# A change to a kernel

A Trainium2 kernel in Tile for eight cores. Each change is traced through the code before it is run; then its result is given, and at the end why.

## The inputs

From the reference program:

~~~python
kernel_name = 'mk_flamingo_gated_d1_seqx_r8_868bf6'
~~~

The reference program's inputs, by name, type and shape, before any split over the cores:

~~~text
x: bfloat16 [4, 256, 256]
ctx_512: bfloat16 [4, 256, 64]
g_xattn: bfloat16 [1]
g_ffn: bfloat16 [1]
L0_xattn_W_k: bfloat16 [64, 64]
L0_xattn_b_k: bfloat16 [64]
L0_xattn_ln_gamma: bfloat16 [256]
L0_xattn_ln_beta: bfloat16 [256]
L0_ffn_router_w: bfloat16 [256, 8]
L0_ffn_w1: bfloat16 [8, 256, 1024]
L0_ffn_w2: bfloat16 [8, 512, 256]
L0_ffn_w_gate: bfloat16 [256, 1024]
L0_ffn_w_up: bfloat16 [256, 1024]
L0_ffn_w_down: bfloat16 [1024, 256]
~~~

## The kernel

This version passes the check below.

~~~python
import struct
import concourse.bass as bass
import concourse.tile as tile
from concourse import mybir
from concourse.libnrt import PhysicalAddress, get_dma_mask_from_physical, logical_to_physical_core_id
BF = mybir.dt.bfloat16
F32 = mybir.dt.float32
I32 = mybir.dt.int32
ACT = mybir.ActivationFunctionType
ALU = mybir.AluOpType
AX = mybir.AxisListType
ENG = mybir.EngineType
C = 96
def input_shard_spec():
    batch = ("core_a", "core_b")
    return {
        "x": (batch, None, None),
        "ctx_512": (batch, None, None),
        "L0_ffn_w1": ("hbm", None, None),
        "L0_ffn_w2": ("hbm", None, None),
        "L0_ffn_w_gate": (None, "hbm"),
        "L0_ffn_w_up": (None, "hbm"),
        "L0_ffn_w_down": ("hbm", None),
    }
def kernel(tc, ins, outs):
    nc = tc.nc
    out = outs[0]
    with (
        tc.sbuf_pool(name="cst", bufs=1) as cst,
        tc.sbuf_pool(name="wk", bufs=2) as wk,
        tc.psum_pool(name="ps", bufs=1) as ps,
        tc.manual_schedule(engines={ENG.Activation, ENG.DVE, ENG.PE, ENG.Pool}),
    ):
        V, S, PE, GP = nc.vector, nc.scalar, nc.tensor, nc.gpsimd
        def sbt(name, shape, dt=F32):
            return cst.tile(shape, dt, name=name)
        def pst(tag, shape, dt=F32, bufs=2):
            return ps.tile(shape, dt, tag=tag, name="p" + tag, bufs=bufs)
        ctx_sb = sbt("ctx_sb", [128, 2, 64], BF)
        x_sb = [sbt(f"x_sb{t}", [128, 256], BF) for t in range(2)]
        wk_sb = sbt("wk_sb", [64, 64], BF)
        gam = sbt("gam", [128, 256], BF)
        bet = sbt("bet", [128, 256], BF)
        rw = sbt("rw", [128, 2, 8], BF)
        gx = sbt("gx", [128, 1], BF)
        gf = sbt("gf", [128, 1], BF)
        wg = sbt("wg", [128, 2, 512], BF)
        wu = sbt("wu", [128, 2, 512], BF)
        wd = sbt("wd", [128, 4, 256], BF)
        w1 = [sbt(f"w1_{e}", [128, 2, 1024], BF) for e in range(4)]
        w2 = [sbt(f"w2_{e}", [128, 4, 256], BF) for e in range(4)]
        nc.sync.dma_start(out=ctx_sb[:], in_=ins["ctx_512"][0].rearrange("(t p) d -> p t d", p=128))
        GP.dma_start(out=wk_sb[:], in_=ins["L0_xattn_W_k"][:, :])
        for t in range(2):
            nc.sync.dma_start(out=x_sb[t][:], in_=ins["x"][0, t * 128:t * 128 + 128, :])
        nc.sync.dma_start(out=gam[:], in_=ins["L0_xattn_ln_gamma"][:].unsqueeze(0).to_broadcast([128, 256]))
        nc.sync.dma_start(out=gx[:], in_=ins["g_xattn"][:].unsqueeze(0).to_broadcast([128, 1]))
        nc.sync.dma_start(out=bet[:], in_=ins["L0_xattn_ln_beta"][:].unsqueeze(0).to_broadcast([128, 256]))
        nc.sync.dma_start(out=gf[:], in_=ins["g_ffn"][:].unsqueeze(0).to_broadcast([128, 1]))
        nc.sync.dma_start(out=wg[:], in_=ins["L0_ffn_w_gate"].rearrange("(k p) f -> p k f", p=128))
        nc.sync.dma_start(out=wu[:], in_=ins["L0_ffn_w_up"].rearrange("(k p) f -> p k f", p=128))
        for e in range(4):
            nc.sync.dma_start(out=w1[e][:], in_=ins["L0_ffn_w1"][e].rearrange("(k p) f -> p k f", p=128))
            nc.sync.dma_start(out=w2[e][:], in_=ins["L0_ffn_w2"][e].rearrange("(k p) f -> p k f", p=128))
            if e == 0:
                nc.sync.dma_start(out=wd[:], in_=ins["L0_ffn_w_down"].rearrange("(k p) f -> p k f", p=128))
        cm = sbt("cm", [128, 128], BF)
        idb = sbt("idb", [128, 128], BF)
        idh = sbt("idh", [128, 128], BF)
        tri = sbt("tri", [128, 128], BF)
        ones = sbt("ones", [128, 512], BF)
        one = ones[:, 0:128]
        iot = sbt("iot", [128, C], BF)
        e5 = sbt("e5", [128, 1])
        V.memset(e5[:], 1e-5)
        S.preload_act_table_set("natural_log_exp_and_others")
        V.memset(idb[:], 0.0)
        V.memset(cm[:], 1.0 / 256)
        GP.affine_select(out=idb[:], in_=idb[:], pattern=[[-1, 128]], base=0, channel_multiplier=1, compare_op=ALU.not_equal, fill=1.0)
        V.memset(ones[:], 1.0)
        V.tensor_scalar(idh[:], idb[:], 0.5, None, ALU.mult)
        par = GP.partition_id() % 2
        GP.dma_start(out=rw[:, :, 0:4], in_=ins["L0_ffn_router_w"][:, bass.ds(par * 4, 4)].rearrange("(k p) e -> p k e", p=128))
        GP.dma_start(out=rw[:, :, 4:8], in_=ins["L0_ffn_router_w"][:, bass.ds(4 - par * 4, 4)].rearrange("(k p) e -> p k e", p=128))
        GP.affine_select(out=tri[:], in_=one, pattern=[[1, 128]], base=0, channel_multiplier=-1, compare_op=ALU.is_gt, fill=0.0)
        GP.iota(iot[:], pattern=[[1, C]], base=0, channel_multiplier=0, allow_small_or_imprecise_dtypes=True)
        def pair(name, w, dt=F32):
            return sbt(name, [128, 2, w], dt)
        s6, mv, cx, nm1, xc = pair("s6", 6), pair("mv", 2), pair("cx", 1), pair("nm1", 1), pair("xc", 256)
        sq, v, lv, q = pair("sq", 256, BF), pair("v", 1), pair("lv", 1), pair("q", 1)
        L, nm, ex, sm = pair("L", 256), pair("nm", 1), pair("ex", 256, BF), pair("sm", 1)
        rs, rt, x1c, lx = pair("rs", 1), pair("rt", 1), pair("x1c", 256, BF), pair("lx", 8)
        hn = [sbt(f"hn{t}", [128, 256], BF) for t in range(2)]
        v2, r2 = pair("v2", 1), pair("r2", 1)
        drt, eT = pair("drt", 128, BF), [sbt(f"eT{t}", [128, 2, 128], BF) for t in range(2)]
        l, m8, mk, mb, pm = pair("l", 8), pair("m8", 8), pair("mk", 4, BF), pair("mb", 4), pair("pm", 4, BF)
        av, dl, th, mh, g2 = pair("av", 1), pair("dl", 4), pair("th", 4), pair("mh", 4), pair("g2", 4, BF)
        hT = sbt("hT", [128, 2, 256], BF)
        xT = sbt("xT", [128, 2, 256], BF)
        cT = sbt("cT", [64, 256], BF)
        cc_sb = sbt("cc_sb", [128, 2, 64], BF)
        G = sbt("G", [64, 64], BF)
        M1 = sbt("M1", [128, 256], BF)
        Mg = sbt("Mg", [128, 256], BF)
        uT = [sbt(f"uT{t}", [128, 128], BF) for t in range(2)]
        cs = sbt("cs", [128, 8])
        eg, eg1, er, tgx, tgf = (sbt(n, [128, 1]) for n in ("eg", "eg1", "er", "tgx", "tgf"))
        cf = sbt("cf", [1, 1])
        part = [sbt(f"part{t}", [128, 256], BF) for t in range(2)]
        every = sbt("every", [128, 4, 512], BF)
        o_sb = [sbt(f"o_sb{t}", [128, 256], BF) for t in range(2)]
        op = [ps.tile([128, 256], F32, name=f"op{t}") for t in range(2)]
        def warm(n, w=512):
            for _ in range(n):
                PE.matmul(dmy[:, 0:w], lhsT=one, rhs=ones[:, 0:w], start=True, stop=True, skip_group_check=True)
        for z in (M1, Mg, *uT):
            V.memset(z[64:128, :], 0.0)
        pmn = pst("u", [128, 65])
        for k in range(2):
            PE.matmul(pmn[:, 0:64], lhsT=cm[:], rhs=ctx_sb[:, k, :], start=(k == 0), stop=(k == 1))
        for k in range(2):
            PE.matmul(pmn[0:64, 64:65], lhsT=ctx_sb[:, k, :], rhs=cm[:, 0:1], start=(k == 0), stop=(k == 1))
        pcT = pst("g", [64, 256], BF)
        for k in range(2):
            PE.transpose(pcT[:, k * 128:k * 128 + 128], ctx_sb[:, k, :], idb[:])
        V.tensor_tensor(cc_sb[:], ctx_sb[:], pmn[:, 0:64].unsqueeze(1).to_broadcast([128, 2, 64]), ALU.subtract)
        V.tensor_scalar(cT[:], pcT[:], pmn[0:64, 64:65], None, ALU.subtract)
        px = [pst("s", [128, 2, 128], BF) for t in range(2)]
        for t in range(2):
            for k in range(2):
                PE.transpose(px[t][:, k, :], x_sb[t][:, k * 128:k * 128 + 128], idb[:])
            S.copy(xT[:, :, t * 128:t * 128 + 128], px[t][:])
            if t == 0:
                pG = pst("g", [64, 64])
                PE.matmul(pG[:], lhsT=wk_sb[:], rhs=wk_sb[:], start=True, stop=True)
                V.tensor_copy(G[:], pG[:])
            V.bn_stats(s6[:, t, :], x_sb[t][:])
        pu = [pst("u", [64, 128]) for t in range(2)]
        pM = pst("g", [64, 256])
        def u_T(t):
            for k in range(2):
                PE.matmul(pu[t][:], lhsT=cc_sb[:, k, :], rhs=xT[:, k, t * 128:t * 128 + 128], start=(k == 0), stop=(k == 1))
            V.tensor_copy(uT[t][0:64, :], pu[t][:])
        PE.matmul(pM[:], lhsT=G[:], rhs=cT[:], start=True, stop=True)
        u_T(0)
        S.copy(M1[0:64, :], pM[:])
        S.activation(eg[:], gx[:], ACT.Exp, scale=2.0)
        sM = [pst("s", [128, 256]) for t in range(2)]
        sG = [pst("g", [128, 256]) for t in range(2)]
        u_T(1)
        for t in range(2):
            V.bn_aggr(mv[:, t, :], s6[:, t, :])
        V.tensor_scalar(cx[:], mv[:, :, 1:2], 1e-5, 256e-6, ALU.add, ALU.mult)
        V.tensor_tensor(Mg[0:64, :], pM[:], gam[0:64, :], ALU.mult)
        for t in range(2):
            PE.matmul(sM[t][:], lhsT=uT[t][:], rhs=M1[:], start=True, stop=True)
        for t in range(2):
            PE.matmul(op[t][:], lhsT=idh[:], rhs=x_sb[t][:], start=True, stop=False, skip_group_check=True)
        for t in range(2):
            PE.matmul(sG[t][:], lhsT=uT[t][:], rhs=Mg[:], start=True, stop=True)
        dmy = pst("u", [128, 512])
        V.tensor_scalar(eg1[:], eg[:], 1.0, None, ALU.add)
        V.reciprocal(er[:], eg1[:])
        V.tensor_scalar(tgx[:], er[:], -2.0, 1.0, ALU.mult, ALU.add)
        V.scalar_tensor_tensor(nm1[:], tgx[:].unsqueeze(1).to_broadcast([128, 2, 1]), -1.0 / 256, mv[:, :, 0:1], ALU.mult, ALU.subtract)
        for t in range(2):
            GP.tensor_scalar(xc[:, t, :], x_sb[t][:], nm1[:, t, :], 1.0, ALU.add, ALU.mult)
        for t in range(2):
            S.activation(sq[:, t, :], sM[t][:], ACT.Square, scale=1.0 / 16, accum_out=v[:, t, :])
            S.activation(lv[:, t, :], v[:, t, :], ACT.Ln, bias=cx[:, t, :])
            S.activation(q[:, t, :], lv[:, t, :], ACT.Exp, scale=-0.5)
        warm(3)
        plg = pst("s", [128, 64])
        plx = pst("u", [128, 24])
        for t in range(2):
            V.scalar_tensor_tensor(L[:, t, :], sG[t][:], q[:, t, :], bet[:], ALU.mult, ALU.add)
            V.tensor_reduce(nm[:, t, :], L[:, t, :], axis=AX.X, op=ALU.max, negate=True)
            S.activation(ex[:, t, :], L[:, t, :], ACT.Exp, bias=nm[:, t, :], accum_out=sm[:, t, :])
        warm(1, 384)
        peT = [pst("g", [128, 2, 128], BF) for t in range(2)]
        for t in range(2):
            for k in range(2):
                PE.transpose(peT[t][:, k, :], ex[:, t, k * 128:k * 128 + 128], idb[:])
            warm(1)
            if t == 0:
                S.copy(eT[0][:], peT[0][:])
                for k in range(2):
                    PE.matmul(plx[:, 0:8], lhsT=one, rhs=rw[:, k, :], start=(k == 0), stop=(k == 1))
                for t_ in range(2):
                    for k in range(2):
                        PE.matmul(plx[:, 8 + 8 * t_:16 + 8 * t_], lhsT=xT[:, k, t_ * 128:t_ * 128 + 128], rhs=rw[:, k, :], start=(k == 0), stop=(k == 1))
        for t in range(2):
            V.reciprocal(rs[:, t, :], sm[:, t, :])
            if t == 1:
                V.tensor_copy(cs[:], plx[:, 0:8])
            V.tensor_tensor(rt[:, t, :], tgx[:], rs[:, t, :], ALU.mult)
            if t == 1:
                V.tensor_copy(eT[1][:], peT[1][:])
            V.scalar_tensor_tensor(x1c[:, t, :], ex[:, t, :], rt[:, t, :], xc[:, t, :], ALU.mult, ALU.add)
            S.activation(sq[:, t, :], x1c[:, t, :], ACT.Square, scale=1.0 / 16, accum_out=v2[:, t, :])
            S.activation(lv[:, t, :], v2[:, t, :], ACT.Ln, bias=e5[:])
            S.activation(r2[:, t, :], lv[:, t, :], ACT.Exp, scale=-0.5)
        def ex_rw(t):
            for k in range(2):
                PE.matmul(plg[:, 24 + 8 * t:32 + 8 * t], lhsT=eT[t][:, k, :], rhs=rw[:, k, :], start=(k == 0), stop=(k == 1))
        ex_rw(0)
        ph = pst("s", [128, 2, 2, 128], BF)
        def h_n(t):
            GP.tensor_scalar(drt[:, t, :], idh[:], 0.0, rt[:, t, :], ALU.add, ALU.mult)
            V.tensor_scalar(hn[t][:], x1c[:, t, :], r2[:, t, :], None, ALU.mult)
        def h_T(t):
            for k in range(2):
                PE.transpose(ph[:, t, k, :], hn[t][:, k * 128:k * 128 + 128], idb[:])
            V.tensor_copy(hT[:, :, t * 128:t * 128 + 128], ph[:, t, :, :])
        def l_x(t):
            V.scalar_tensor_tensor(lx[:, t, :], cs[:], nm1[:, t, :], plx[:, 8 + 8 * t:16 + 8 * t], ALU.mult, ALU.add)
        l_x(0)
        h_n(0)
        l_x(1)
        ex_rw(1)
        warm(3)
        for t in range(2):
            V.scalar_tensor_tensor(l[:, t, :], plg[:, 24 + 8 * t:32 + 8 * t], rt[:, t, :], lx[:, t, :], ALU.mult, ALU.add)
        h_T(0)
        warm(1)
        h_n(1)
        for t in range(2):
            V.max(m8[:, t, :], l[:, t, :])
        V.tensor_tensor(av[:], m8[:, :, 0:1], m8[:, :, 1:2], ALU.add)
        V.tensor_tensor(mk[:], l[:, :, 0:4], m8[:, :, 1:2].to_broadcast([128, 2, 4]), ALU.is_ge)
        V.scalar_tensor_tensor(dl[:], av[:].to_broadcast([128, 2, 4]), -0.5, l[:, :, 0:4], ALU.mult, ALU.add)
        V.tensor_scalar(mb[:], mk[:], -512.0, 512.0, ALU.mult, ALU.add)
        S.preload_act_table_set("silu_and_others")
        sel = [[sbt(f"sel{t}{h}", [128, 2, C], BF) for h in range(2)] for t in range(2)]
        selg = [sbt(f"selg{t}", [128, 4, C], BF) for t in range(2)]
        hs = [sbt(f"hs{h}", [128, 2, 2 * C], BF) for h in range(2)]
        st = [sbt(f"st{t}", [C, 4, 128], BF) for t in range(2)]
        bc = [128, 2, C]
        def select(eng, t, h, io):
            return eng.tensor_tensor(sel[t][h][:], io[:].unsqueeze(1).to_broadcast(bc), pm[:, t, 2 * h:2 * h + 2].unsqueeze(2).to_broadcast(bc), ALU.is_equal)
        def weigh(eng, t, h):
            return eng.tensor_tensor(selg[t][:, 2 * h:2 * h + 2, :], sel[t][h][:], g2[:, t, 2 * h:2 * h + 2].unsqueeze(2).to_broadcast(bc), ALU.mult)
        pgs, pus = [], []
        def shared_up(c, t, half):
            if t == 0 and half == 0:
                pgs.append(pst("g", [128, 2, 256]))
                pus.append(pst("u", [128, 2, 256]))
            pp, w = ((pgs, wg), (pus, wu))[half]
            for f in range(2):
                cc = (c * 2 + f) * 128
                for k in range(2):
                    PE.matmul(pp[c][:, f, t * 128:t * 128 + 128], lhsT=w[:, k, cc:cc + 128], rhs=hT[:, k, t * 128:t * 128 + 128], start=(k == 0), stop=(k == 1))
        def shared_act(c):
            sg = wk.tile([128, 2, 256], BF, name="sg")
            S.activation(sg[:], pgs[c][:], ACT.Silu)
            return sg
        def shared_mul(sg, pu):
            ac = wk.tile([128, 2, 256], BF, name="ac")
            V.scalar_tensor_tensor(ac[:], sg[:], tgf[:], pu[:], ALU.mult, ALU.mult)
            return ac
        def attention(t):
            PE.matmul(op[t][:], lhsT=drt[:, t, :], rhs=ex[:, t, :], start=False, stop=False, skip_group_check=True)
        def shared_down(c, ac, fs_=(0, 1), ts=(0, 1)):
            for f in fs_:
                for t in ts:
                    PE.matmul(op[t][:], lhsT=ac[:, f, t * 128:t * 128 + 128], rhs=wd[:, c * 2 + f, :], start=False, stop=False, skip_group_check=True)
        def expert_up(e, hs):
            pg = pst("g", [128, 4, C])
            pu = pst("u", [128, 4, C])
            for (pp, o) in ((pg, 0), (pu, 512)):
                for f in range(4):
                    for k in range(2):
                        PE.matmul(pp[:, f, :], lhsT=w1[e][:, k, o + f * 128:o + f * 128 + 128], rhs=hs[:, k, e % 2 * C:e % 2 * C + C], start=(k == 0), stop=(k == 1))
            sg = wk.tile([128, 4, C], BF, name="esg")
            S.activation(sg[:], pg[:], ACT.Silu)
            ac = wk.tile([128, 4, C], BF, name="eac")
            V.tensor_tensor(ac[:], sg[:], pu[:], ALU.mult)
            return ac
        def expert_down(e, ac):
            p = pst("s", [C, 256])
            for f in range(4):
                PE.matmul(p[:], lhsT=ac[:, f, :], rhs=w2[e][:, f, :], start=(f == 0), stop=(f == 3))
            y = sbt(f"y{e}", [C, 256], BF)
            (S.copy if e % 2 == 1 else V.tensor_copy)(y[:], p[:])
            return y
        def scatter(e, t):
            PE.matmul(op[t][:], lhsT=st[t][:, e, :], rhs=y[e][:], start=False, stop=(e == 3), skip_group_check=True)
        shared_up(0, 0, 0)
        shared_up(0, 0, 1)
        h_T(1)
        shared_up(1, 0, 0)
        pos = plg[:, 40:48].rearrange("p (t e) -> p t e", t=2)
        cnt = plg[:, 48:52]
        PE.matmul(pos[:, 0, :], lhsT=tri[:], rhs=mk[:, 0, :], start=True, stop=True)
        PE.matmul(pos[:, 1, :], lhsT=one, rhs=mk[:, 0, :], start=True, stop=False)
        PE.matmul(pos[:, 1, :], lhsT=tri[:], rhs=mk[:, 1, :], start=False, stop=True)
        PE.matmul(cnt, lhsT=one, rhs=mk[:, 0, :], start=True, stop=False)
        PE.matmul(cnt, lhsT=one, rhs=mk[:, 1, :], start=False, stop=True)
        V.tensor_tensor(pm[:], mb[:], pos, ALU.add)
        for h in range(2):
            for t in range(2):
                select(V, t, h, iot)
        shared_up(1, 0, 1)
        for half in range(2):
            shared_up(0, 1, half)
        for t in range(2):
            S.activation(th[:, t, :], dl[:, t, :], ACT.Tanh, scale=r2[:, t, :])
        S.activation(tgf[:], gf[:], ACT.Tanh)
        def gather(h):
            p = pst("s", [128, 2, 2 * C])
            for k in range(2):
                for t in range(2):
                    PE.matmul(p[:, k, :], lhsT=hn[t][:, k * 128:k * 128 + 128], rhs=sel[t][h][:].rearrange("p e c -> p (e c)"), start=(t == 0), stop=(t == 1))
            S.copy(hs[h][:], p[:])
        sg0 = shared_act(0)
        shared_up(1, 1, 0)
        gather(0)
        V.tensor_reduce(cf[:], cnt[0:1, :], axis=AX.X, op=ALU.max)
        ac0 = shared_mul(sg0, pus[0])
        V.tensor_scalar(mh[:], mk[:], 0.5, tgf[:], ALU.mult, ALU.mult)
        V.scalar_tensor_tensor(g2[:], th[:], 1.0, mh[:], ALU.add, ALU.mult)
        for h in range(2):
            for t in range(2):
                weigh(GP, t, h)
        with tc.collective(replica_groups=[list(range(8))], shared_outs=[every[:]], shared_ins=[p[:] for p in part], sems=4) as cc:
            shared_up(1, 1, 1)
            sg1 = shared_act(1)
            gather(1)
            most = nc.values_load(cf[:].bitcast(I32), engines=(ENG.PE, ENG.Activation, ENG.DVE), skip_runtime_bounds_check_because="a count of tokens is 0 to 256")
            ac1 = shared_mul(sg1, pus[1])
            a = [None] * 4
            y = [None] * 4
            a[0] = expert_up(0, hs[0])
            shared_down(0, ac0)
            a[1] = expert_up(1, hs[0])
            y[0] = expert_down(0, a[0])
            pst_ = pst("s", [C, 8, 128], BF)
            for t in range(2):
                for e in range(4):
                    PE.transpose(pst_[:, 4 * t + e, :], selg[t][:, e, :], idb[:])
            S.copy(st[0][:], pst_[:, 0:4, :])
            V.tensor_copy(st[1][:], pst_[:, 4:8, :])
            a[2] = expert_up(2, hs[1])
            y[1] = expert_down(1, a[1])
            a[3] = expert_up(3, hs[1])
            y[2] = expert_down(2, a[2])
            scatter(0, 0)
            scatter(1, 0)
            attention(0)
            attention(1)
            y[3] = expert_down(3, a[3])
            shared_down(1, ac1, ts=(0,))
            scatter(2, 0)
            shared_down(1, ac1, (0,), ts=(1,))
            scatter(0, 1)
            scatter(3, 0)
            shared_down(1, ac1, (1,), ts=(1,))
            for e in (1, 2, 3):
                scatter(e, 1)
            fb = tc.alloc_semaphore("overflow")
            fg, fu, fs = pst("g", [128, 512]), pst("u", [128, 512]), pst("s", [128, 512])
            fsb = fs[:].bitcast(BF)
            io, hr = sbt("io", [128, C], BF), sbt("hr", [128, 2, 4 * C], BF)
            fsg, fac, fy = sbt("fsg", [128, 4, C], BF), sbt("fac", [128, 4, C], BF), sbt("fy", [C, 256], BF)
            with tc.If(most > struct.unpack("i", struct.pack("f", C))[0], preferred_fallthrough_block=False):
                finished = {}
                with tc.tile_critical(name="overflow", done=finished):
                    n = 0
                    def step(eng, *fns):
                        nonlocal n
                        eng.wait_ge(fb, n)
                        for f in fns:
                            i = f()
                        i.then_inc(fb, 1)
                        n += 1
                    for r in range(1, -(-256 // C)):
                        step(V, lambda: V.tensor_scalar(io[:], iot[:], float(r * C), None, ALU.add))
                        step(V, *[lambda t=t, h=h: select(V, t, h, io) for t in range(2) for h in range(2)])
                        step(V, *[lambda t=t, h=h: weigh(V, t, h) for t in range(2) for h in range(2)])
                        for k in range(2):
                            step(PE, *[lambda t=t, h=h: PE.matmul(fs[:, h * 2 * C:h * 2 * C + 2 * C], lhsT=hn[t][:, k * 128:k * 128 + 128], rhs=sel[t][h][:].rearrange("p e c -> p (e c)"), start=(t == 0), stop=(t == 1)) for h in range(2) for t in range(2)])
                            step(V, lambda: V.tensor_copy(hr[:, k, :], fs[:, 0:4 * C]))
                        for t in range(2):
                            step(PE, *[lambda e=e: PE.transpose(fsb[0:C, e * 128:e * 128 + 128], selg[t][:, e, :], idb[:]) for e in range(4)])
                            step(V, lambda: V.tensor_copy(st[t][:].rearrange("p e c -> p (e c)"), fsb[0:C, 0:512]))
                        for e in range(4):
                            step(PE, *[lambda pp=pp, o=o, f=f, k=k: PE.matmul(pp[:, f * C:f * C + C], lhsT=w1[e][:, k, o + f * 128:o + f * 128 + 128], rhs=hr[:, k, e * C:e * C + C], start=(k == 0), stop=(k == 1)) for (pp, o) in ((fg, 0), (fu, 512)) for f in range(4) for k in range(2)])
                            step(S, lambda: S.activation(fsg[:].rearrange("p f c -> p (f c)"), fg[:, 0:4 * C], ACT.Silu))
                            step(V, lambda: V.tensor_tensor(fac[:].rearrange("p f c -> p (f c)"), fsg[:].rearrange("p f c -> p (f c)"), fu[:, 0:4 * C], ALU.mult))
                            step(PE, *[lambda f=f: PE.matmul(fs[0:C, 0:256], lhsT=fac[:, f, :], rhs=w2[e][:, f, :], start=(f == 0), stop=(f == 3)) for f in range(4)])
                            step(V, lambda: V.tensor_copy(fy[:], fs[0:C, 0:256]))
                            step(PE, *[lambda t=t: PE.matmul(op[t][:], lhsT=st[t][:, e, :], rhs=fy[:], start=False, stop=False, skip_group_check=True) for t in range(2)])
                    finished[(fb, n)] = [io, hr, fsg, fac, fy, fg, fu, fs, *op, *sel[0], *sel[1], *selg, *st, iot, pm, g2, *hn, idb, *w1, *w2]
            for t in range(2):
                S.copy(part[t][:], op[t][:])
            for arm in tc.SwitchCoreId([ENG.Pool, ENG.DVE, ENG.SP], n=256):
                me = int(arm) % 128
                base = arm.logical - arm.logical % 8
                r = arm.logical % 8
                def core(q):
                    return logical_to_physical_core_id(base + q, arm.node_id_4)
                def pnc(q):
                    return PhysicalAddress.from_phys(core(q), node_id=arm.node_id_4).pnc
                def engines(q, to):
                    return bin(get_dma_mask_from_physical(core(q), core(to))).count("1")
                if r == 0:
                    cc.wait_entry_barrier(synchronizes=[every[:]])
                    for t in range(2):
                        c0, c1 = t * 256, t * 256 + 256
                        cc.wait_inc(cc.sems[t], engines(1, 0), acquire=[every[:, 0, c0:c1]])
                        V.tensor_tensor(o_sb[t][:], part[t][:], every[:, 0, c0:c1], ALU.add)
                        GP.dma_start(out=out[0, t * 128:t * 128 + 128, :], in_=o_sb[t][:])
                    for t in range(2):
                        c0, c1 = t * 256, t * 256 + 256
                        cc.wait_inc(cc.sems[2 + t], sum(engines(q, 0) for q in (2, 4, 6)), acquire=[every[:, 1:4, c0:c1]])
                        nc.sync.dma_start(out=out[1:4, t * 128:t * 128 + 128, :].rearrange("b p d -> p b d"), in_=every[:, 1:4, c0:c1])
                elif r == 1:
                    for t in range(2):
                        cc.remote_dma(every[:, 0, t * 256:t * 256 + 256], part[t][:], remote_sem=cc.sems[t], pid=pnc(0), routing_id=arm.pa.rid,
                                      dma_engine_mask=get_dma_mask_from_physical(me, core(0)))
                elif r % 2:
                    for t in range(2):
                        cc.remote_sem_update(cc.sems[t], pid=pnc(r - 1), routing_id=arm.pa.rid, release_for_reading=[part[t][:]],
                                             dma_engine_mask=get_dma_mask_from_physical(me, core(r - 1)))
                    for t in range(2):
                        cc.wait_inc(cc.sems[2 + t], engines(r - 1, 0), acquire_for_writing=[part[t][:]], block_collective=True)
                else:
                    for t in range(2):
                        cc.wait_inc(cc.sems[t], engines(r + 1, r), acquire=[part[t][:]], block_collective=True)
                        cc.remote_dma_fused([bass.RemoteDMATransfer(
                            srcs=[bass.Src(part[t][:]), bass.Src(part[t][:], pnc=pnc(r + 1), read_sem=cc.sems[2 + t].sem)],
                            dsts=[bass.Dst(every[:, r // 2, t * 256:t * 256 + 256], rid=arm.pa.rid, pnc=pnc(0), write_sem=cc.sems[2 + t].sem)],
                            dma_engine_mask=get_dma_mask_from_physical(me, core(0)), alu_op=bass.HOSTGEN_ALU_ADD)])
~~~

## The check

Each version is built for the chip and then run in the instruction-level simulator with its race detector on. The run must end, and the outputs must be finite and agree with the reference within bounds. A version can fail by a data race, a semaphore race, a deadlock, NaN or inf, wrong values, a read of memory that it has not written, or a refusal by the build. The simulator fills memory that was never written with NaN and refuses most reads of bytes that still belong to an earlier tile. Tile gives a tile its slot at its first write; tiles of one tag take their slots in the order in which the code first writes them, while other ready work may be reordered; a deadlock over slots is found when the kernel is built. The race detector takes semaphore waits and drains, with what follows from them, as order. Queue order serves between TensorE's matmuls and transposes, except in the row-tile case below; on another engine it does not order a compute instruction's write after an earlier compute instruction's read, whatever the distance. It also counts as data races, when nothing orders them, two engines on one PSUM bank and 32-partition quadrant, reads included; two matmuls from different row tiles of one tiling mode into one bank and quadrant; and two Pool instructions in which different Q7 cores both read or both write the same 16 partitions, the cores being counted from each operand's start partition. A wait on an engine's compute instruction covers its earlier compute instructions. Most reads of SBUF or PSUM bytes last written under another tensor's name are refused, padding included.

## Change 1, to the kernel above

~~~diff
--- before.py
+++ after.py
@@ -206,7 +206,6 @@
         ex_rw(0)
         ph = pst("s", [128, 2, 2, 128], BF)
         def h_n(t):
-            GP.tensor_scalar(drt[:, t, :], idh[:], 0.0, rt[:, t, :], ALU.add, ALU.mult)
             V.tensor_scalar(hn[t][:], x1c[:, t, :], r2[:, t, :], None, ALU.mult)
         def h_T(t):
             for k in range(2):
@@ -214,11 +213,16 @@
             V.tensor_copy(hT[:, :, t * 128:t * 128 + 128], ph[:, t, :, :])
         def l_x(t):
             V.scalar_tensor_tensor(lx[:, t, :], cs[:], nm1[:, t, :], plx[:, 8 + 8 * t:16 + 8 * t], ALU.mult, ALU.add)
+        for t in range(2):
+            GP.tensor_scalar(drt[:, t, :], idh[:], 0.0, rt[:, t, :], ALU.add, ALU.mult)
         l_x(0)
         h_n(0)
         l_x(1)
         ex_rw(1)
-        warm(3)
+        warm(1)
+        for t in range(2):
+            PE.matmul(op[t][:], lhsT=drt[:, t, :], rhs=ex[:, t, :], start=False, stop=False, skip_group_check=True)
+        warm(1)
         for t in range(2):
             V.scalar_tensor_tensor(l[:, t, :], plg[:, 24 + 8 * t:32 + 8 * t], rt[:, t, :], lx[:, t, :], ALU.mult, ALU.add)
         h_T(0)
@@ -231,6 +235,9 @@
         V.scalar_tensor_tensor(dl[:], av[:].to_broadcast([128, 2, 4]), -0.5, l[:, :, 0:4], ALU.mult, ALU.add)
         V.tensor_scalar(mb[:], mk[:], -512.0, 512.0, ALU.mult, ALU.add)
         S.preload_act_table_set("silu_and_others")
+        S.activation(tgf[:], gf[:], ACT.Tanh)
+        for t in range(2):
+            S.activation(th[:, t, :], dl[:, t, :], ACT.Tanh, scale=r2[:, t, :])
         sel = [[sbt(f"sel{t}{h}", [128, 2, C], BF) for h in range(2)] for t in range(2)]
         selg = [sbt(f"selg{t}", [128, 4, C], BF) for t in range(2)]
         hs = [sbt(f"hs{h}", [128, 2, 2 * C], BF) for h in range(2)]
@@ -258,8 +265,6 @@
             ac = wk.tile([128, 2, 256], BF, name="ac")
             V.scalar_tensor_tensor(ac[:], sg[:], tgf[:], pu[:], ALU.mult, ALU.mult)
             return ac
-        def attention(t):
-            PE.matmul(op[t][:], lhsT=drt[:, t, :], rhs=ex[:, t, :], start=False, stop=False, skip_group_check=True)
         def shared_down(c, ac, fs_=(0, 1), ts=(0, 1)):
             for f in fs_:
                 for t in ts:
@@ -273,7 +278,7 @@
                         PE.matmul(pp[:, f, :], lhsT=w1[e][:, k, o + f * 128:o + f * 128 + 128], rhs=hs[:, k, e % 2 * C:e % 2 * C + C], start=(k == 0), stop=(k == 1))
             sg = wk.tile([128, 4, C], BF, name="esg")
             S.activation(sg[:], pg[:], ACT.Silu)
-            ac = wk.tile([128, 4, C], BF, name="eac")
+            ac = sbt(f"eac{e}", [128, 4, C], BF)
             V.tensor_tensor(ac[:], sg[:], pu[:], ALU.mult)
             return ac
         def expert_down(e, ac):
@@ -297,15 +302,15 @@
         PE.matmul(cnt, lhsT=one, rhs=mk[:, 0, :], start=True, stop=False)
         PE.matmul(cnt, lhsT=one, rhs=mk[:, 1, :], start=False, stop=True)
         V.tensor_tensor(pm[:], mb[:], pos, ALU.add)
-        for h in range(2):
-            for t in range(2):
-                select(V, t, h, iot)
+        for t in range(2):
+            select(V, t, 0, iot)
+        V.tensor_scalar(mh[:], mk[:], 0.5, tgf[:], ALU.mult, ALU.mult)
+        select(V, 0, 1, iot)
+        V.scalar_tensor_tensor(g2[:], th[:], 1.0, mh[:], ALU.add, ALU.mult)
+        select(V, 1, 1, iot)
         shared_up(1, 0, 1)
         for half in range(2):
             shared_up(0, 1, half)
-        for t in range(2):
-            S.activation(th[:, t, :], dl[:, t, :], ACT.Tanh, scale=r2[:, t, :])
-        S.activation(tgf[:], gf[:], ACT.Tanh)
         def gather(h):
             p = pst("s", [128, 2, 2 * C])
             for k in range(2):
@@ -317,8 +322,6 @@
         gather(0)
         V.tensor_reduce(cf[:], cnt[0:1, :], axis=AX.X, op=ALU.max)
         ac0 = shared_mul(sg0, pus[0])
-        V.tensor_scalar(mh[:], mk[:], 0.5, tgf[:], ALU.mult, ALU.mult)
-        V.scalar_tensor_tensor(g2[:], th[:], 1.0, mh[:], ALU.add, ALU.mult)
         for h in range(2):
             for t in range(2):
                 weigh(GP, t, h)
@@ -330,32 +333,26 @@
             ac1 = shared_mul(sg1, pus[1])
             a = [None] * 4
             y = [None] * 4
-            a[0] = expert_up(0, hs[0])
-            shared_down(0, ac0)
-            a[1] = expert_up(1, hs[0])
-            y[0] = expert_down(0, a[0])
+            for e in range(3):
+                a[e] = expert_up(e, hs[e // 2])
             pst_ = pst("s", [C, 8, 128], BF)
             for t in range(2):
                 for e in range(4):
                     PE.transpose(pst_[:, 4 * t + e, :], selg[t][:, e, :], idb[:])
             S.copy(st[0][:], pst_[:, 0:4, :])
             V.tensor_copy(st[1][:], pst_[:, 4:8, :])
-            a[2] = expert_up(2, hs[1])
+            a[3] = expert_up(3, hs[1])
+            y[0] = expert_down(0, a[0])
             y[1] = expert_down(1, a[1])
-            a[3] = expert_up(3, hs[1])
+            shared_down(0, ac0, ts=(1,))
             y[2] = expert_down(2, a[2])
-            scatter(0, 0)
-            scatter(1, 0)
-            attention(0)
-            attention(1)
             y[3] = expert_down(3, a[3])
+            shared_down(0, ac0, ts=(0,))
             shared_down(1, ac1, ts=(0,))
-            scatter(2, 0)
-            shared_down(1, ac1, (0,), ts=(1,))
-            scatter(0, 1)
-            scatter(3, 0)
-            shared_down(1, ac1, (1,), ts=(1,))
-            for e in (1, 2, 3):
+            for e in range(4):
+                scatter(e, 0)
+            shared_down(1, ac1, ts=(1,))
+            for e in range(4):
                 scatter(e, 1)
             fb = tc.alloc_semaphore("overflow")
             fg, fu, fs = pst("g", [128, 512]), pst("u", [128, 512]), pst("s", [128, 512])
~~~

### Trace

1. Hunks in order.
 - Hunk 1: `GP.tensor_scalar(drt[:, t, :], ...)` leaves `h_n`.
 - Hunk 2: both `drt` writes are issued before `l_x(0)`. `warm(3)` becomes `warm(1)`, two matmuls into `op[0]`, `op[1]`, then `warm(1)`.
 - Hunk 3: `tgf` and `th` Tanh move up, right after the silu table preload.
 - Hunk 4: `attention` is deleted.
 - Hunk 5: `eac` leaves the two-slot pool `wk` and becomes `eac0`..`eac3` in `cst`.
 - Hunk 6: the selects are interleaved with `mh` and `g2`; the old Tanh lines go.
 - Hunk 7: the old `mh` and `g2` lines go.
 - Hunk 8: experts 0, 1, 2 go up first, then the `pst_` transposes, expert 3 up, and the downs; `shared_down` and `scatter` are regrouped (tags "g", "u", "s", `esg`, banks of `op`).

2. Do both `drt` halves have their input when GP runs them? `V.tensor_tensor(rt[:, t, :], tgx[:], rs[:, t, :], ALU.mult)` for t = 0 and 1 stands in the loop above, and `idh` is written near the start. Pool reads SBUF only, with the same operands as before: a 0.0 immediate and a [128,1] pointer. Both writes start at partition 0, so each Q7 core keeps its own 16 partitions. GP waits only for earlier DVE work, so no cycle begins here.

3. Early attention matmul: is `op[t]` already open? `PE.matmul(op[t][:], lhsT=idh[:], rhs=x_sb[t][:], start=True, stop=False, ...)` is issued before the `sG` matmuls, hence earlier on PE, and matmuls complete in order. The Trainium skill's PSUM page says a matmul without `first_mm` accumulates where the bit is set; the x matmul covered all 128 partitions and 256 columns. Each `op` tile has its own bank: 2 for "u", 2 for "g", 2 for "s", 2 for `op` make 8. No other group's start flag reaches those banks. The rhs `ex` was completed by the Exp activations and is never rewritten. Attention is still added exactly once per t, since both later calls are gone with the function.

4. Is a caller of `attention` left? The old calls `attention(0)` and `attention(1)` are both removed in hunk 8, and the overflow block does not use that name. No NameError.

5. Fewer warm matmuls: `dmy` is never read, and two `warm(1)` around the matmuls plus the one after `h_T(0)` still end before `shared_up(0, 0, 1)`. Tag "u" goes dmy, plx, pus0, pus1. `plx` is last read by `l_x(1)`, issued on DVE before any `pus` write. No slot is held longer in a circle.

6. The Tanh pair: does it read something not yet written? `gf` comes from DMA, `dl` from the V line just above, `r2` from the earlier S loop. S stands after the last Exp/Ln (`r2`), and between preload and `shared_act(0)` only Tanh runs, the same functions after the same preload as in the old text. S waits for `dl`, which needs `l`, which needs `ex_rw(1)`; all are earlier in their queues. `ex_rw(1)` does not depend on S after that point: `eT[1]` is a DVE copy. This closes.

7. New DVE order: pm, sel00, sel10, mh, sel01, g2, sel11. `mh` waits for S `tgf`; `g2` waits for S `th` and for `mh`. S at that point has waited only for `dl`, four lines earlier on DVE. The expressions are unchanged: mh = mk*0.5*tgf, g2 = (th+1)*mh. A same-engine `mh` to `g2` read needs a semaphore on DVE, and Tile tracks that RAW dependency. `weigh(GP, ...)` comes after all of them, so the values are the same.

8. Tag "s" by hand: plg (slot A), ph (B), gather0, gather1, pst_, down0, down1, down2, down3, fs. If slots rotate, gather0 takes A after the `cf` reduce reads `cnt`. That reduce depends on the count matmuls and earlier DVE work, not on gather0. gather1 takes B after `h_T(1)`. pst_ needs gather0's copy to `hs[0]`, on S before `esg0`. down0 needs the copy to `hs[1]`. down1 needs both `st` copies: S after silu0..2, V after eac0..2. down2 needs the V copy of y0, which stands after eac3, which needs only up3, issued before down0. down3 needs the S copy of y1, after silu3. Apart from gather0's wait for the `cf` reduce, which stands just after it in the code, all point backward. fs needs down2's slot, read by V.

9. Tags "g" and "u" with three ups in a row: pg0 needs sg0's Silu, pg1 needs sg1's, pg2 needs silu of expert 0, pg3 silu of expert 1. pu0 needs ac0, pu1 needs ac1, pu2 needs eac0, pu3 needs eac1. For expert 2, PE waits for S silu0 and V eac0, which need only up0 on PE. No later PE instruction is involved.

10. `esg` keeps two slots: silu2 waits for eac0 and silu3 for eac1, both earlier on DVE. Would `eac` have been trouble? With two slots eac2 waits for down0; that is removed by `sbt(f"eac{e}", ...)`. Each is 4*96*2 = 768 bytes per partition; four take 3072 against 1536. Among the largest tiles are w1 at 16 KiB and w2 at 8 KiB, so growth is negligible. The name eac is distinct from `fac`.

11. Does PE in pst_ wait on a weigh that cannot run? `selg` on GP needs sel and `g2`, both DVE instructions ahead of `ac0`, and GP's earlier work is `drt`. The transposes stand before up3, so V and S copies of `st` get their data. The tile is [96, 8, 128] bf16, 2048 bytes, one bank, unchanged.

12. `op` sums by hand. t=0: x, attention, shared chunk 0 (f 0,1), chunk 1, scatters 0..3 with stop on e=3. t=1: x, attention, chunk 0 (between down1 and down2), chunk 1, scatters 0..3. Every term appears once per t. `shared_down(0, ac0, ts=(1,))` and `ts=(0,)` together cover the old both-t call. `ac0` and `ac1` hold the two `wk` slots and have no third user.

13. Reads of y and st: `scatter(e, 0)` comes after all four `expert_down`, so each `y[e]` is assigned in Python and copied by S or V earlier in its queue. `st[0]`, `st[1]` are written before the downs.

14. Overflow block: fb steps start on V writing `io`, then `sel`. Could V overwrite `sel` while GP weigh still reads? V's copy `st[1]` waited for the transposes, which waited for the weigh instructions, so that is ordered. Gather reads of `sel` on PE precede up0, which V waited for in eac0. V rewriting `st` after the last `scatter(3, 1)`: the preceding fb step is on PE, and its increment covers earlier PE instructions. The entry waits that Tile makes for the critical section are not printed; the tile list is unchanged and no tile in it got a later reader on an unlinked engine.

15. `S.copy(part[t][:], op[t][:])` reads after the last matmuls or the critical section, through the `finished` list. The opening of the collective, its `SwitchCoreId` arms and its four semaphores are untouched, so the counts there stay.

16. Weighing: the riskiest new access is the early accumulate into `op[t]`, closed by the `start=True` x matmul ahead on the PE queue; the next is four ups before any down, closed by the four separate `eac` tiles. No slot cycle, lost term or unwritten read was found, so a pass is expected, with residual doubt over the unseen entry waits of the critical section.

Verdict before the run: it passes the check (chance of passing: 90 in 100).

### Result

The version passed the check.

## Why change 1 passed

A near version read memory that it had not written, or went out of bounds:

~~~text
concourse.bass_interp.WorkerFailure: Worker process crashed during simulation: 1 (exit code 1), 2 (exit code 1), 3 (exit code 1), 4 (exit code 1), 5 (exit code 1), 6 (exit code 1), 7 (exit code 1), 8 (exit code 1)
Worker 1 raised RuntimeError: Attempt to read data for sbuf tensor drt_187 (id: 54) accessed memory that's uninitialized
(The other workers' errors are in this exception's `raised`, and on stderr.)
~~~

From that version to this one:

~~~diff
--- before.py
+++ after.py
@@ -207,5 +207,4 @@
         ph = pst("s", [128, 2, 2, 128], BF)
         def h_n(t):
-            GP.tensor_scalar(drt[:, t, :], idh[:], 0.0, rt[:, t, :], ALU.add, ALU.mult)
             V.tensor_scalar(hn[t][:], x1c[:, t, :], r2[:, t, :], None, ALU.mult)
         def h_T(t):
@@ -215,4 +214,6 @@
         def l_x(t):
             V.scalar_tensor_tensor(lx[:, t, :], cs[:], nm1[:, t, :], plx[:, 8 + 8 * t:16 + 8 * t], ALU.mult, ALU.add)
+        for t in range(2):
+            GP.tensor_scalar(drt[:, t, :], idh[:], 0.0, rt[:, t, :], ALU.add, ALU.mult)
         l_x(0)
         h_n(0)
~~~

The easiest place to break was the moved attention matmul. `PE.matmul(op[t][:], lhsT=drt[:, t, :], rhs=ex[:, t, :], ...)` now runs for both t between two `warm(1)` calls, ahead of `h_T(0)` and of `h_n(1)`. Its operand `drt` must be written by an earlier line for both halves.

The line that keeps it right is the new loop `GP.tensor_scalar(drt[:, t, :], idh[:], 0.0, rt[:, t, :], ALU.add, ALU.mult)` over t, placed before `l_x(0)`. Its inputs `rt` and `idh` are already produced, and Tile then makes the matmul wait for Pool.

The near version kept that write inside `h_n`. There `h_n(0)` came before the matmuls but `h_n(1)` only after them, so the t = 1 matmul read a half that nothing had yet written. Its message, an uninitialized read of `drt_187`, names the tensor; by the code order it can only be the t = 1 half, since `h_n(0)` had written the other.

The accumulation itself holds because `lhsT=idh[:], rhs=x_sb[t][:], start=True` stands earlier on the PE queue and, by the PSUM page, a later matmul without `first_mm` adds where the bit is set.

On a chip. No chip run of this version is shown, and a pass in the simulator leaves that open.

The trace in hindsight. The forecast was right. Steps 2 and 3 decided it: `drt` written for both t before its first read, and `op` opened earlier. Step 2 did not spell out that `h_n(1)` comes after the new matmuls, which is what makes the moved write necessary.

Step 10 is false in one place: "w1 at 16 KiB and w2 at 8 KiB" should read 4096 bytes per partition for each `w1` tile (2*1024*2) and 2048 for each `w2` (4*256*2), so 16 KiB and 8 KiB are the totals of four. The growth of 1536 bytes stands. Step 7 miscounts with "four lines earlier on DVE": between `dl` and `mh` stand `mb`, the copy in `h_T(1)`, `pm` and two selects, so `dl` is six instructions ahead of `mh`; the order that the step rests on holds.

Step 8 assumed slots rotate, and step 14 rested on entry waits that are not printed. The pass settles the slot doubt for the build; whether the overflow arm ran is not shown.

To carry over. When a matmul is moved ahead of helper calls that also write its operand, check for every index that the write is issued before the read; here `h_n(1)` came after the moved matmul, so the write had to leave the helper.
